# A change to a kernel

A Trainium2 kernel in raw Bass. Each change is traced through the code before it is run; then its result is given, and at the end why.

## The inputs

From the reference program:

~~~python
kernel_name = 'mk_xattn_ffn_d1_seqx_r4_6f6e0c'
~~~

The reference program's inputs, by name, type and shape:

~~~text
x: float32 [8, 512, 512]
ctx_512: float32 [8, 1601, 128]
L0_xattn_Wq: float32 [512, 512]
L0_xattn_Wkv_expand: float32 [1024, 128]
L0_xattn_Wout: float32 [512, 512]
L0_ffn_router_w: float32 [4096, 512]
L0_ffn_router_b: float32 [4096]
L0_ffn_expert_w: float32 [8, 512, 512]
L0_ffn_expert_b: float32 [8, 512]
~~~

## The kernel

This version passes the check below. Parts that the changes do not touch are left out, as marked.

~~~python
from contextlib import ExitStack
import concourse.bass as bass
from concourse import mybir
ALU = mybir.AluOpType
ACT = mybir.ActivationFunctionType
F32 = mybir.dt.float32
F32R = mybir.dt.float32r
BF16 = mybir.dt.bfloat16
AX_X = mybir.AxisListType.X
P = 128
B, S, H = 8, 512, 512
NH, HD = 16, 32
KC = H // P
QB = S // P
HC = P // HD
NE, O = 8, 512
ND = NE - 1
NT = B * S // P
NB = B * KC
# ... lines 20 to 22 left out
STACK = 3 * HD
SHIFT_ROWS = 2
STACK_DMAS = 3 * HC // 2
SCALE = float(HD) ** -0.5
EPS = 1e-5
MASKED = -1e30
BIAS_PARTS = 3
def build(nc, x, ctxT, wqT, wkvT, woT, routerT, router_b, expertT, expert_b, out):
    ctx = ExitStack()
    with ctx:
# ... lines 33 to 49 left out
        ident = keep("ident", [P, P], F32)
# ... lines 51 to 59 left out
        zero = keep("zero", [P, 1], F32)
        turn = keep("turn", [P, 1], F32)
        att = Place(keep.at)
        wq_h = att("wq_h", [P, KC, H], F32R)
        wq_l = att("wq_l", [P, KC, H], F32R)
        wkv_h = att("wkv_h", [P, 2 * H], F32R)
        wkv_l = att("wkv_l", [P, 2 * H], F32R)
        xt = att("xt", [P, QB, H], F32)
        xnT_h = att("xnT_h", [P, KC, S], F32R)
        xnT_l = att("xnT_l", [P, KC, S], F32R)
        ctx_raw = att("ctx_raw", [P, S], F32)
        ctx_h = att("ctx_h", [P, S], F32R)
        ctx_l = att("ctx_l", [P, S], F32R)
        early = (att.at - keep.at) // (4 * KC * O)
        v_sb = att("v_sb", [P, QB, H], F32)
        qk = att("qk", [P, 4, S], F32R)
        QH, QL, KH, KL = range(4)
        qk_st = [att(f"qk_st{i}", [P, 2, HC, S], F32R) for i in range(KC)]
        pT_at = att.at
        pT = [att(f"pT{kb}", [P, HC, S - kb * P], F32) for kb in range(QB)]
        pT_end = att.at
# ... lines 81 to 91 stand in the diff
        wo_h = att("wo_h", [P, KC, H], F32R)
        wo_l = att("wo_l", [P, KC, H], F32R)
        xr = att("xr", [P, 2, H], F32)
        raw = Place(pT_at)
        wq_raw = raw("wq_raw", [P, KC, H], F32)
        wkv_raw = raw("wkv_raw", [P, 2 * H], F32)
        wo_raw = raw("wo_raw", [P, KC, H], F32)
        ffn = Place(keep.at)
        raw_at = ffn.at
        w_l = ffn("w_l", [P, NE, KC, O], F32R)
        w_raw = ffn("w_raw", [P, NE, KC, O], F32, at=raw_at)
        w_h = ffn("w_h", [P, NE, KC, O], F32R)
        w_h_end = ffn.at
        xb = [ffn(f"xb{i}", [P, H], F32) for i in range(2)]
        hT = [ffn(f"hT{i}", [P, 2, KC, P], F32R) for i in range(2)]
        hT_h = [hT[i][:, 0] for i in range(2)]
        hT_l = [hT[i][:, 1] for i in range(2)]
        slot = 4 * KC * O
        hole_l = raw_at + slot * ND
        hole_h = raw_at + slot * (NE + ND)
        ev_b = ffn("ev_b", [P, 3, O], F32, at=hole_l)
# ... lines 113 to 148 left out
        pairs = [ctx.enter_context(nc.psum_tensor(f"pair{i}", [P, 2, 512], F32)) for i in range(2)]
        ps = [ctx.enter_context(nc.psum_tensor(f"ps{i}", [P, 512], F32)) for i in range(4, 8)]
        s_ps = pairs[0]
# ... lines 152 to 155 left out
        r_ps = d_ps[0:HC * QB, 0:P]
# ... lines 157 to 162 left out
        names = """
            const_z const_one const_mask wkv_in wq_in wo_in w_hi w_lo x_in ctx_in ln_st ln_var ln_rs ln_nm ln_nb xn_ok xT_mm xT_hi xT_lo ctx_split q_mm q_hi q_lo
            k_mm k_hi k_lo stacked0 stacked1 st_ones v_mm v_ok scores negmax turned nm_hi nm_lo rows_in shifted exps causal added pv summed
# ... lines 166 to 232 left out
        def over_batches(eng, body, epilogue):
            body(0, True, True, True)
            with eng.Fori(1, B - 2) as b:
                body(b, False, True, True)
            body(B - 2, False, True, False)
            body(B - 1, False, False, False)
            epilogue()
        block = ctx.enter_context(nc.Block())
        @block.sync
        def _(sp):
            sp.dma_start(xt[:], x[0:S, :].rearrange("(i p) h -> p i h", p=P)).then_inc(s["x_in"], 16)
# ... lines 244 to 247 left out
            def rows(n, c):
                sp.wait_ge(s["nm_hi"], n + 1)
                sp.wait_ge(s["nm_lo"], n + 1)
                for k, part in enumerate((nm_h, nm_l)):
                    row = slice(STACK + k, STACK + k + 1)
                    sp.dma_start(f32(qk_st[c][row, 0].rearrange("p h (i q) -> p (h i) q", q=P)),
                                 f32(part[0:HC * QB, :])).then_inc(s["rows_in"], 16)
            def stack(n, c):
# ... lines 256 to 259 left out
                for pair in range(2):
                    for g, (q, k) in enumerate(((QH, KH), (QL, KH), (QH, KL))):
                        for hh in (2 * pair, 2 * pair + 1):
                            sp.dma_start(f32(qk_st[c][g * HD:(g + 1) * HD, :, hh]),
                                         f32(qk[hh * HD:(hh + 1) * HD, q:k + 1:k - q]))\
                                .then_inc(s[f"stacked{pair}"], 16)
            def tokens(ap, b):
                return ap[b * S:(b + 1) * S, :].rearrange("(i p) h -> p i h", p=P)
# ... lines 268 to 270 left out
            def block(ap, b, i):
                return ap[b * S + i * P:b * S + (i + 1) * P, :]
# ... lines 273 to 280 left out
            def body(b, first, more, further):
                for c in range(KC):
                    n = b * KC + c
                    if c == 0 and more:
                        sp.wait_ge(s["ctx_split"], (b + 1) * 2)
                        sp.dma_start(ctx_raw[:], ctxT[(b + 1) * P:(b + 2) * P, :]).then_inc(s["ctx_in"], 16)
                    if not first:
                        if c == 0:
                            load_residual(b - 1, 0)
                            load_residual(b - 1, 1)
                        elif c == 1:
                            store_sum(b - 1, 0)
                            load_residual(b - 1, 2)
                        elif c == 2:
                            store_sum(b - 1, 1)
                            load_residual(b - 1, 3)
                            store_sum(b - 1, 2)
                        else:
                            store_sum(b - 1, 3)
                    if more or c < KC - 1:
                        rows(n + 1, (c + 1) % KC)
                    if more or c == 0:
                        stack(n + AHEAD, (c + AHEAD) % KC)
                    if c == 0 and further:
                        load_x(b + 2)
                    if not more and c == 0:
                        sp.wait_ge(s["q_mm"], NB)
                        sp.wait_ge(s["k_mm"], NB)
                        sp.wait_ge(s["v_mm"], B * QB)
                        sp.dma_start(bias_raw[0:ND, :], router_b[1:NE, :]).then_inc(s["bias_in"], 16)
                        sp.dma_start(bias_zero_row[0:ND, :], router_b[0:1, :].broadcast_to([ND, O]))\
                            .then_inc(s["bias_in"], 16)
                        sp.dma_start(w_raw[:, EARLY], r_v[:, 0]).then_inc(s["diff0_in"], 16)
                        for e in range(1, EARLY - 1):
                            sp.dma_start(w_raw[:, e - 1], r_v[:, e]).then_inc(s[f"diff{e}_in"], 16)
                    if not more and c == 1:
                        for e in range(EARLY - 1, EARLY + 1):
                            sp.dma_start(w_raw[:, e - 1], r_v[:, e]).then_inc(s[f"diff{e}_in"], 16)
# ... lines 319 to 322 left out
            def epilogue():
                load_residual(B - 1, 0)
                load_residual(B - 1, 1)
                for i in range(2, QB):
                    sp.wait_ge(s["o_lo"], NB - QB + i)
                    sp.dma_start(o_sb[i - 1][:], block(x, B - 1, i)).then_inc(s[f"xr_in{i % 2}"], 16)
                sp.wait_ge(s["shifted"], NB * UNITS)
                load_block(0, 0, "xb_in")
                load_block(1, 1, "xb_in")
                sp.wait_ge(s["bias_zero"], 1)
                for k in range(BIAS_PARTS):
                    sp.wait_ge(s["bias_split"], k + 1)
                    sp.dma_start(bias_rows[k * ND:(k + 1) * ND, :], bias_parts[k][0:ND, :])\
                        .then_inc(s["bias_put"], 16)
                sp.wait_ge(s["summed"], NB)
                sp.dma_start(w_zero[:], r_v[:, 0]).then_inc(s["base_in"], 16)
                sp.wait_ge(s["fw_diff"], EARLY)
                sp.dma_start(w_raw[:, 5], r_v[:, 6]).then_inc(s["diff6_in"], 16)
                sp.wait_ge(s["bias_put"], 16 * BIAS_PARTS)
                sp.dma_start(w_raw[:, 6], r_v[:, 7]).then_inc(s["diff7_in"], 16)
                for i in range(QB):
                    sp.wait_ge(s["x1_ok"], (B - 1) * QB + i + 1)
                    sp.dma_start(block(x1, B - 1, i), last_sum(i)).then_inc(s[f"x1_out{i % 2}"], 16)
                for k in range(2):
                    sp.wait_ge(s[f"x1_out{k}"], B * QB // 2 * 16)
# ... lines 348 to 354 left out
            for b in range(B):
                body(b, b == 0, b < B - 1, b < B - 2)
            epilogue()
# ... lines 358 to 415 left out
            with sp.Fori(0, NT // 2 - 1) as pair:
                t = pair * 2
# ... lines 418 to 421 left out
        def _(pe):
# ... lines 423 to 426 left out
            def norm_turn(g, i, bank):
                pe.wait_ge(s["xn_ok"], g + 1)
                for k in range(KC):
                    mm = pe.transpose(j_ps[bank][:, k * P:(k + 1) * P], xt[:, i, k * P:(k + 1) * P], ident[:])
                mm.then_inc(s["xT_mm"], 1)
            def queries(n, c, k):
# ... lines 433 to 436 left out
                mm = three(pe, j_ps[1][:], wq_h[:, k, cols], wq_l[:, k, cols], xnT_h[:, k, :], xnT_l[:, k, :],
                           k == 0, k == KC - 1)
                if k == KC - 1:
                    mm.then_inc(s["q_mm"], 1)
# ... lines 441 to 446 left out
            def values(kb):
                rows = slice(kb * P, (kb + 1) * P)
                three(pe, j_ps[0][:], ctx_h[:, rows], ctx_l[:, rows], wkv_h[:, H:2 * H], wkv_l[:, H:2 * H],
                      True, True)\
                    .then_inc(s["v_mm"], 1)
            def project_out(b, i, c, bank):
                rows = slice(i * P, (i + 1) * P)
                if i == 0:
                    pe.wait_ge(s["o_hi"], b * KC + c + 1)
                    pe.wait_ge(s["o_lo"], b * KC + c + 1)
                mm = three(pe, j_ps[bank][:], oT_h[:, c, rows], oT_l[:, c, rows], wo_h[:, c, :], wo_l[:, c, :],
                           c == 0, c == KC - 1)
                if c == KC - 1:
                    mm.then_inc(s["wo_mm"], 1)
            def scores(n, c, v):
                u = n * UNITS + v
                i, pair = block_of(v), v % 2
                w = (i + 1) * P
                if v < 2:
                    pe.wait_ge(s[f"stacked{pair}"], (n + 1) * (16 * STACK_DMAS))
                if some(u):
# ... lines 468 to 477 stand in the diff
                if some(n - 1):
                    pe.wait_ge(s["o_ok"], n - 1)
                pe.transpose(r_ps, nmax[:, c % 2, :], ident[:]).then_inc(s["turned"], 1)
            def shifted_scores(n, c, v, final=False):
                u = n * UNITS + v
                dst = s_ps if final and v % 2 else e_ps
                kb, pair = v // 2, v % 2
                w = S - kb * P
                if v == 0:
                    pe.wait_ge(s["rows_in"], (n + 1) * (16 * SHIFT_ROWS))
                if final and v:
                    if v >= 2:
                        pe.wait_ge(s["exps"], u - 1)
                elif some(u):
                    pe.wait_ge(s["exps"], u)
                for j in range(2):
                    hh = 2 * pair + j
                    mm = pe.matmul(dst[:, j, 0:w], qk_st[c][0:STACK + SHIFT_ROWS, 1, hh, kb * P:(kb + 1) * P],
                                   qk_st[c][0:STACK + SHIFT_ROWS, 0, hh, kb * P:S], start=True, stop=True)
                mm.then_inc(s["shifted"], 1)
            def values_of(n, c, b, kb):
# ... lines 499 to 503 left out
                for hh in range(HC):
                    h = c * HC + hh
                    mm = pe.matmul(o_ps[hh * HD:(hh + 1) * HD, kb * P:S], v_sb[:, kb, h * HD:(h + 1) * HD],
                                   pT[kb][:, hh, :], start=(kb == 0), stop=(kb == QB - 1),
                                   tile_position=(0, hh * HD), skip_group_check=True)
                if kb > 0:
                    mm.then_inc(s["pv"], 1)
            def first_sums(n, turned):
# ... lines 512 to 514 left out
                for hh in range(HC):
                    mm = pe.matmul(d_ps[hh * HD:(hh + 1) * HD, 0:P], ones[:], pT[0][:, hh, 0:P],
                                   start=True, stop=True, tile_position=(0, hh * HD), skip_group_check=True)
                mm.then_inc(s["pv"], 1)
            def other_sums(n):
                pe.wait_ge(s["added"], (n + 1) * ADDS)
                for hh in range(HC):
                    mm = pe.matmul(d_ps[hh * HD:(hh + 1) * HD, P:S], ones[:], acc[:, hh, :],
                                   start=True, stop=True, tile_position=(0, hh * HD), skip_group_check=True)
                mm.then_inc(s["summed"], 1)
            def last_group(kb):
                n, c, b = NB - 1, KC - 1, B - 1
# ... lines 527 to 530 left out
                for hh in range(HC):
                    h = c * HC + hh
                    pe.matmul(last_o_ps[hh * HD:(hh + 1) * HD, kb * P:S], v_sb[:, kb, h * HD:(h + 1) * HD],
                              pT[kb][:, hh, :], start=(kb == 0), stop=(kb == QB - 1),
                              tile_position=(0, hh * HD), skip_group_check=True)
                for hh in range(HC):
                    mm = pe.matmul(last_d_ps[hh * HD:(hh + 1) * HD, kb * P:S], ones[:], pT[kb][:, hh, :],
                                   start=(kb == 0), stop=(kb == QB - 1), tile_position=(0, hh * HD),
                                   skip_group_check=True)
                mm.then_inc(s["summed" if kb == QB - 1 else "pv"], 1)
            def finish_group(n, c, b):
                values_of(n, c, b, QB - 2)
                values_of(n, c, b, QB - 1)
                other_sums(n)
            pe.wait_ge(s["const_one"], 1)
            for i in range(QB):
                if i >= 2:
                    freed("LNT", i - 2)
                norm_turn(i, i, i % 2)
            pe.wait_ge(s["w_hi"], 1)
            pe.wait_ge(s["w_lo"], 1)
            freed("LNT", QB - 2)
            keys(0, 0, 0)
            pe.wait_ge(s["w_hi"], 2)
            pe.wait_ge(s["w_lo"], 2)
            freed("LNT", QB - 1)
            for k in range(KC):
                queries(0, 0, k)
            freed("K", 0)
            keys(1, 0, 0)
# ... lines 561 to 567 stand in the diff
            freed("Q", 1)
            for k in range(KC):
                queries(2, 2, k)
            freed("K", 1)
            keys(2, 0, 0)
            for v in range(LEAD):
                scores(1, 1, v)
            pe.wait_ge(s["st_ones"], KC)
            pe.wait_ge(s["w_hi"], 3)
            pe.wait_ge(s["w_lo"], 3)
            def body(b, first, more, further):
                last = not more
                held = [("K", b * KC + AHEAD - 1), ("Q", b * KC + AHEAD - 1)]
                def take(bank, task, k):
                    freed(*held[bank])
                    held[bank] = (task, k)
                for c in range(KC):
                    n = b * KC + c
                    ahead = more or c == 0
                    def project(v):
                        i, chunk = out_block(c, v)
                        if chunk == 0:
# ... lines 590 to 629 left out
            def epilogue():
                last_group(QB - 1)
                pe.wait_ge(s["exps"], NB * UNITS)
                for i in range(QB):
                    for c in range(KC - 1):
                        project_last(i, c)
                turn_block(0, 0)
                for i in range(QB):
                    project_last(i, KC - 1)
            def project_last(i, c):
                rows = slice(i * P, (i + 1) * P)
                if i == 0:
                    pe.wait_ge(s["o_hi"], (B - 1) * KC + c + 1)
                    pe.wait_ge(s["o_lo"], (B - 1) * KC + c + 1)
                mm = three(pe, l_ps[i], oT_h[:, c, rows], oT_l[:, c, rows], wo_h[:, c, :], wo_l[:, c, :],
                           c == 0, c == KC - 1)
                if c == KC - 1:
                    mm.then_inc(s["wo_mm"], 1)
            def turn_block(t, i):
# ... lines 649 to 653 left out
                for k in range(KC):
                    mm = pe.transpose(h_ps[:, k * P:(k + 1) * P], xb[i][:, k * P:(k + 1) * P], ident[:])
                mm.then_inc(s["hT_mm"], 1)
            over_batches(pe, body, epilogue)
            pe.wait_ge(s["sel_ok"], BIAS_PARTS)
            pe.wait_ge(s["bias_put"], 16 * BIAS_PARTS)
            def route(t, i, more, loading):
                pe.wait_ge(s["hT_hi"], t + 1)
                pe.wait_ge(s["hT_lo"], t + 1)
                for k in range(ND):
                    if loading:
                        pe.wait_ge(s["fw_hi"], k + 1)
                        pe.wait_ge(s["fw_lo"], k + 1)
                        if k < QB:
                            pe.wait_ge(s["x1_ok"], (B - 1) * QB + k + 1)
# ... lines 669 to 672 left out
                    for c in range(KC):
                        mm = three(pe, bank, hT_h[i][:, c], hT_l[i][:, c], w_h[:, k, c, :], w_l[:, k, c, :],
                                   False, c == KC - 1)
                    mm.then_inc(s["lg_mm"], 1)
# ... lines 677 to 680 left out
            with pe.Fori(1, NT // 2 - 1) as pair:
                t = pair * 2
# ... lines 683 to 686 left out
            def turn_c(t, i):
# ... lines 688 to 690 left out
                pe.transpose(c_ps[:, 0:P], c_pad[i][:], ident[:]).then_inc(s["cT_mm"], 1)
# ... lines 692 to 696 left out
            def experts(t, i, pair, more, loading):
                if loading:
                    turn_c(t, i)
                pe.wait_ge(s[f"hT_in{i}"], (pair + 1) * 16)
                if not loading:
                    weigh_biases(t, i)
                for e in range(NE):
# ... lines 704 to 713 left out
                    for k in range(KC):
                        mm = three(pe, l_ps[e % 4], hT_h[i][:, k], hT_l[i][:, k], w_h[:, e, k, :],
                                   w_l[:, e, k, :], k == 0, k == KC - 1)
                    mm.then_inc(s["y_mm"], 1)
# ... lines 718 to 725 left out
            with pe.Fori(1, NT // 2 - 1) as pair:
                for i in range(2):
                    experts(pair * 2 + i, i, pair, True, False)
# ... lines 729 to 731 left out
        def _(act):
# ... lines 733 to 752 left out
            def hi_shift(n):
# ... lines 754 to 756 left out
                act.activation(nm_h[0:HC * QB, :], r_ps, ACT.Copy).then_inc(s["nm_hi"], 1)
# ... lines 758 to 782 left out
            def body(b, first, more, further):
                last = not more
                for c in range(KC):
                    n = b * KC + c
                    ahead = more or c == 0
                    for v in range(UNITS):
                        u = n * UNITS + v
                        kb, pair = v // 2, 2 * (v % 2)
                        src = s_ps if last and c == KC - 1 and v % 2 else e_ps
                        if v == TURN and (more or c < KC - 1):
                            hi_shift(n + 1)
                        act.wait_ge(s["shifted"], u + 1)
                        if some(n):
                            act.wait_ge(s["pv"], (n - 1) * QB + kb + 1)
                            act.wait_ge(s["added"], (n - 1) * ADDS + max(v - 1, v % 2 + 1))
                        act.activation(pT[kb][:, pair:pair + 2, :], src[:, :, 0:S - kb * P], ACT.Exp, bias=zero[:])\
                            .then_inc(s["exps"], 1)
                        if c == 0 and v in VALUE:
                            kv = VALUE[v]
                            act.wait_ge(s["v_mm"], b * QB + kv + 1)
                            if some(b):
                                act.wait_ge(s["pv"], (b * KC - 1) * QB + kv + 1)
                            act.activation(v_sb[:, kv, :], j_ps[0][:], ACT.Copy).then_inc(s["v_ok"], 1)
                        if QUERY.get(v) == KC - 1 and ahead:
                            hi_of(n + AHEAD, QH, "q", 1)
                        if c == 0 and more:
                            for i in TURNED.get(v, ()):
                                turned_tokens((b + 1) * QB + i, i, i % 2)
                        if v == KEY and ahead:
                            hi_of(n + AHEAD, KH, "k", key_bank(c))
                        if (c, v) in SPLIT and not (first and c == 0) and not (last and (c, v) == SPLIT_LATE):
                            d = SPLIT[c, v]
                            hi_outputs(n - c + d, d % KC, b if d >= 0 else b - 1)
                        if c == 2 and v in (1, 2, 3, 4) and further:
                            norm_tokens((b + 2) * QB + v - 1, v - 1)
            def epilogue():
                hi_outputs(NB - 2, KC - 2, B - 1)
                for k in range(4):
                    hi_router(k)
                hi_outputs(NB - 1, KC - 1, B - 1)
                hi_block(0, 0)
                for k in range(4, ND):
                    hi_router(k)
# ... lines 826 to 831 left out
            over_batches(act, body, epilogue)
            def firsts(t, group):
# ... lines 834 to 844 left out
                for j, e in enumerate(es):
                    now = at + len(es) + 2 * j
                    act.wait_ge(s["first_step"], now)
                    act.activation(junk[:], over[j][:], ACT.Sign, accum_out=sign_sum[:, i, e:e + 1])\
                        .then_inc(s["first_step"], 1)
                    act.wait_ge(s["first_step"], now + 1)
                    act.activation(over[j][:], over[j][:], ACT.Tanh, scale=0.5,
                                   accum_out=tanh_sum[:, i, e:e + 1]).then_inc(s["first_step"], 1)
# ... lines 853 to 862 left out
            def tanh_gap(t):
# ... lines 864 to 868 left out
                act.activation(w2[:], gap, ACT.Tanh, scale=0.5, accum_out=th_sum[:, t % 2:t % 2 + 1])\
# ... lines 870 to 879 left out
            def copy_logits(t, k):
                act.wait_ge(s["lg_mm"], t * ND + k + 1)
                if t == 0 and k == 6:
                    act.wait_ge(s["x1_out0"], B * QB // 2 * 16)
                    act.wait_ge(s["x1_out1"], B * QB // 2 * 16)
# ... lines 885 to 958 left out
        def _(dve):
# ... lines 960 to 976 left out
                    dve.wait_ge(s["x_in"], (b + 1) * 16)
                statistics(b * QB + i, i, xt[:, i, :], "ln")
                mean_variance(b * QB + i, i, "ln")
            def norm_block(i):
                normed(i, i, xt[:, i, :], xt[:, i, :], "ln", "xn_ok")
            def turned_tokens(g, i, bank):
                dve.wait_ge(s["xT_hi"], g + 1)
                cols = slice(i * P, (i + 1) * P)
                dve.tensor_tensor(xnT_l[:, :, cols], j_ps[bank][:].rearrange("p (k q) -> p k q", k=KC),
                                  f32(xnT_h[:, :, cols]), ALU.subtract).then_inc(s["xT_lo"], 1)
            def lo_of(n, part, name, bank):
                dve.wait_ge(s[name + "_hi"], n + 1)
                full, hi = j_ps[bank], f32(qk[:, part - 1])
                if name == "q":
                    dve.scalar_tensor_tensor(qk[:, part], full[:], SCALE, hi, ALU.mult, ALU.subtract)\
                        .then_inc(s["q_lo"], 1)
                else:
                    dve.tensor_tensor(qk[:, part], full[:], hi, ALU.subtract).then_inc(s["k_lo"], 1)
            def maxima(n, c, v):
                u = n * UNITS + v
                i, pair = block_of(v), v % 2
# ... lines 998 to 1006 stand in the diff
                    dve.wait_ge(s["rows_in"], n * (16 * SHIFT_ROWS))
                rows = slice(0, HC * QB)
                dve.tensor_tensor(nm_l[rows, :], r_ps, f32(nm_h[rows, :]), ALU.subtract).then_inc(s["nm_lo"], 1)
            def reciprocals(n, c, v, sums=d_ps):
                if v == SUMMED:
                    dve.wait_ge(s["summed"], n + 1)
                    before = n - (0, 3, 3, 2)[c]
                    if some(before):
                        dve.wait_ge(s["o_lo"], before)
                cols = slice(*DIVIDED[v])
                dve.reciprocal(o_sb[OUT_BUF[c]][:, cols], sums[:, cols]).then_inc(s["recips"], 1)
            def scaled(n, c, totals=o_ps):
                dve.wait_ge(s["recips"], (n + 1) * len(DIVIDED))
                o = o_sb[OUT_BUF[c]]
                dve.tensor_tensor(o[:], totals[:], o[:], ALU.mult).then_inc(s["o_ok"], 1)
            def residual(b, i, bank):
                dve.wait_ge(s[f"xr_in{i % 2}"], (b * (QB // 2) + i // 2 + 1) * 16)
                dve.wait_ge(s["wo_mm"], b * QB + i + 1)
                dve.tensor_tensor(xr[:, i % 2, :], j_ps[bank][:], xr[:, i % 2, :], ALU.add).then_inc(s["x1_ok"], 1)
            def residual_last(i):
                dve.wait_ge(s[f"xr_in{i % 2}"], ((B - 1) * (QB // 2) + i // 2 + 1) * 16)
                dve.wait_ge(s["wo_mm"], (B - 1) * QB + i + 1)
                dve.tensor_tensor(last_sum(i), l_ps[i], last_sum(i), ALU.add).then_inc(s["x1_ok"], 1)
            for i in range(QB):
                block_statistics(0, i)
            norm_block(0)
            norm_block(1)
            lo_weight(0, wkv_l, wkv_raw, wkv_h)
            for i in range(2, QB):
                turned_tokens(i - 2, i - 2, i % 2)
                norm_block(i)
            lo_weight(1, wq_l, wq_raw, wq_h)
            turned_tokens(2, 2, 0)
            turned_tokens(3, 3, 1)
            lo_of(0, KL, "k", 0)
            lo_of(0, QL, "q", 1)
# ... lines 1043 to 1048 stand in the diff
            for i in range(QB):
                block_statistics(1, i)
            lo_of(2, QL, "q", 1)
            lo_of(2, KL, "k", 0)
            for v in range(LEAD):
                maxima(1, 1, v)
            def body(b, first, more, further):
                last = not more
                for c in range(KC):
                    n = b * KC + c
                    ahead = more or c == 0
                    for v in range(UNITS):
                        if v == TURN and (more or c < KC - 1):
                            lo_shift(n + 1)
                        if c == 0 and more:
                            for i in TURNED.get(v, ()):
                                turned_tokens((b + 1) * QB + i, i, i % 2)
                        if c in (1, 2) and not first and v % QB == QB - 1:
                            residual(b - 1, out_block(c, v)[0], 0)
                        g, vv = target(c, v)
                        if more or c + g < KC:
                            maxima(n + g, (c + g) % KC, vv)
                        if not (first and c == 0):
                            if v in DIVIDED:
                                reciprocals(n - 1, (c - 1) % KC, v)
                            if v == 4:
                                scaled(n - 1, (c - 1) % KC)
                        if QUERY.get(v) == KC - 1 and ahead:
                            lo_of(n + AHEAD, QL, "q", 1)
                        if v == KEY and ahead:
                            lo_of(n + AHEAD, KL, "k", key_bank(c))
                        if c == 1 and v >= QB and further:
                            block_statistics(b + 2, v - QB)
                        if last and (c, v) in BIAS_STEPS:
                            split_bias(BIAS_STEPS.index((c, v)))
                        if last and (c, v) in PREPARED:
                            diff_router(PREPARED.index((c, v)))
# ... lines 1086 to 1092 left out
            def epilogue():
                dve.wait_ge(s["shifted"], NB * UNITS)
                dve.memset(bias_rows[:], 0.0).then_inc(s["bias_zero"], 1)
                stats2(0, 0)
                mean_variance(0, 0, "ln2")
                lo_router(0)
                norm2(0, 0)
                for v in DIVIDED:
                    reciprocals(NB - 1, KC - 1, v, last_d_ps)
                scaled(NB - 1, KC - 1, last_o_ps)
                lo_router(1)
                lo_block(0, 0)
                residual_last(0)
                residual_last(1)
                residual_last(2)
                residual_last(3)
                lo_router(2)
                stats2(1, 1)
                mean_variance(1, 1, "ln2")
                lo_router(3)
                norm2(1, 1)
                for k in range(4, ND):
                    lo_router(k)
# ... lines 1116 to 1122 left out
            def norm2(t, i):
                normed(t, i, xb[i][:], xb[i][:], "ln2", "hn_ok")
            def lo_router(e):
                dve.wait_ge(s["fw_hi"], e + 1)
                dve.tensor_tensor(w_l[:, e], w_raw[:, e], f32(w_h[:, e]), ALU.subtract).then_inc(s["fw_lo"], 1)
            def split_bias(step):
                rows = slice(0, ND)
                raw = bias_raw[rows, :]
                part = [p[rows, :] for p in bias_parts]
                if step == 0:
                    dve.wait_ge(s["bias_in"], 32)
                    dve.tensor_tensor(raw, raw, bias_zero_row[rows, :], ALU.subtract).then_inc(s["bias_diff"], 1)
                elif step == 1:
                    dve.wait_ge(s["bias_diff"], 1)
                    dve.tensor_copy(part[0], raw).then_inc(s["bias_split"], 1)
                elif step == 2:
                    dve.wait_ge(s["bias_split"], 1)
                    dve.tensor_tensor(raw, raw, part[0], ALU.subtract).then_inc(s["bias_rest_ok"], 1)
                elif step == 3:
                    dve.wait_ge(s["bias_rest_ok"], 1)
                    dve.tensor_copy(part[1], raw).then_inc(s["bias_split"], 1)
# ... lines 1144 to 1150 stand in the diff
                lg = logits[t % 2]
                at = t * STEPS
                if piece == 0:
                    dve.wait_ge(s[f"lg_in{t % 2}"], (t // 2 + 1) * 16)
                    dve.tensor_tensor(tree[:, 2:5], lg[:, 0:3], lg[:, 3:6], ALU.max)
                    dve.tensor_tensor(tree[:, 6:9], lg[:, 0:3], lg[:, 3:6], ALU.min)
                    if t:
                        dve.wait_ge(s["th_ok"], t)
                    dve.tensor_scalar(tree[:, 5], lg[:, 6], 0.0, None, ALU.max)
                    dve.tensor_scalar(tree[:, 9], lg[:, 6], 0.0, None, ALU.min).then_inc(s["top"], 1)
                elif piece == 1:
                    dve.wait_ge(s["top"], at + 1)
                    dve.tensor_tensor(tree[:, 0:2], tree[:, 2:4], tree[:, 4:6], ALU.max)
                    dve.tensor_tensor(tree[:, 2:4], tree[:, 2:4], tree[:, 4:6], ALU.min).then_inc(s["top"], 1)
                    dve.tensor_tensor(tree[:, 6:8], tree[:, 6:8], tree[:, 8:10], ALU.max).then_inc(s["top"], 1)
                else:
                    dve.wait_ge(s["top"], at + 3)
                    dve.tensor_tensor(tree[:, 4], tree[:, 0], tree[:, 1], ALU.min)
                    dve.tensor_tensor(tree[:, 6:8], tree[:, 6:8], tree[:, 2:4], ALU.max).then_inc(s["top"], 1)
                    dve.wait_ge(s["top"], at + 4)
                    dve.tensor_tensor(tree[:, 8:10], tree[:, 0:7:6], tree[:, 1:8:6], ALU.max).then_inc(s["top"], 1)
# ... lines 1172 to 1181 left out
            def finish_c(t, i, step):
                if step == 0:
                    dve.tensor_scalar(c_taken[:, i, NE - 1:NE], th_sum[:, i:i + 1], -0.5, 0.5 * O, ALU.mult, ALU.add)\
                        .then_inc(s["c_half"], 1)
                    dve.wait_ge(s["first_step"], (t + 1) * FIRSTS)
                    dve.tensor_tensor(c_first[:, 1:NE], tanh_sum[:, i, 1:NE], sign_sum[:, i, 1:NE], ALU.add)\
# ... lines 1188 to 1193 left out
                elif step == 2:
                    dve.wait_ge(s["c_half"], t * 4 + 3)
                    dve.scalar_tensor_tensor(c_all[:, t, 1:NE], c_first[:, 1:NE],
                                             0.5, c_diff[:, 1:NE], ALU.mult, ALU.add, accum_out=c_rest[:])\
                        .then_inc(s["c_half"], 1)
                else:
                    dve.wait_ge(s["c_half"], (t + 1) * 4)
                    dve.tensor_scalar(c_all[:, t, 0:1], c_rest[:], -1.0, float(O),
                                      ALU.mult, ALU.add).then_inc(s["c_ok"], 1)
            def weigh(t, e):
                i = t % 2
                at = t * COUNTS
                if e < NE - 1:
# ... lines 1207 to 1212 left out
                    dve.scalar_tensor_tensor(taken_ps[(e + 1) % 2], counted, 0.0, taken_ps[e % 2],
                                             ALU.is_equal, ALU.add).then_inc(s["count"], 1)
                if e == 1:
                    dve.wait_ge(s["w2_ok"], t + 1)
                if e:
                    dve.wait_ge(s["count"], at + e + 1)
                    dve.scalar_tensor_tensor(scrap[:, e % 2, :], taken_ps[e % 2], 1.0, w2[:], ALU.min,
                                             ALU.mult, accum_out=c_taken[:, i, e - 1:e]).then_inc(s["c_sum"], 1)
# ... lines 1221 to 1265 left out
            def expert(t, e):
                i = t % 2
                if e == 0:
                    dve.wait_ge(s[f"xe_in{i}"], (t // 2 + 1) * 16)
                    dve.wait_ge(s["cb_mm"], t + 1)
                    dve.tensor_tensor(xb[i][:], b_ps[:], xb[i][:], ALU.add).then_inc(s["acc"], 1)
                dve.wait_ge(s["y_mm"], t * NE + e + 1)
                dve.wait_ge(s["acc"], t * (NE + 1) + e + 1)
                dve.scalar_tensor_tensor(xb[i][:], l_ps[e % 4], c_now[i][:, e:e + 1], xb[i][:], ALU.mult,
                                         ALU.add).then_inc(s["acc"], 1)
            dve.wait_ge(s["pad_z"], 3)
            dve.wait_ge(s["c_ok"], 1)
            put_c(0, 0)
            for e in range(5):
                lo_expert(e)
            for t in range(NT):
                pieces = expert_pieces(t)
                for e in range(NE):
                    expert(t, e)
                    if t == 0 and e < 3:
                        lo_expert(5 + e)
                    if e == 0 and t + 1 < NT:
                        dve.wait_ge(s["c_ok"], t + 2)
                        put_c(t + 1, (t + 1) % 2)
                    if e in (1, 3, 5) and e // 2 < len(pieces):
                        post(*pieces[e // 2])
# ... lines 1292 to 1298 stand in the diff
            pool.memset(eps[:], EPS).then_inc(s["const_z"], 1)
            pool.memset(zero[:], 0.0).then_inc(s["const_z"], 1)
            pool.memset(ones[:], 1.0).then_inc(s["const_z"], 1)
# ... lines 1302 to 1308 stand in the diff
            def split_context(b):
                pool.wait_ge(s["ctx_in"], (b + 1) * 16)
                if some(b * KC):
                    pool.wait_ge(s["k_mm"], b * KC)
                    pool.wait_ge(s["v_mm"], b * QB)
                pool.tensor_tensor(ctx_h[:], ctx_raw[:], zero[:].broadcast_to([P, S]), ALU.add).then_inc(s["ctx_split"], 1)
# ... lines 1315 to 1324 stand in the diff
                    pool.memset(f32(st[rows, 1]), 1.0).then_inc(s["st_ones"], 1)
            def lo_outputs(n, c):
                pool.wait_ge(s["o_hi"], n + 1)
                pool.tensor_tensor(oT_l[:, c, :], o_sb[OUT_BUF[c]][:], f32(oT_h[:, c, :]), ALU.subtract)\
                    .then_inc(s["o_lo"], 1)
            def deviation(g, slot, name):
                pool.wait_ge(s[name + "_var"], g + 1)
                if some(g + 1 - SLOTS[name]):
                    pool.wait_ge(s[NORMED[name]], g + 1 - SLOTS[name])
                r = rstd[:, slot:slot + 1]
                pool.tensor_tensor(r, moments[:, slot, 1:2], eps[:], ALU.add).then_inc(s[name + "_rs"], 1)
                pool.wait_ge(s[name + "_rs"], g * 2 + 1)
                pool.tensor_tensor(r, r, minus_half[:], ALU.pow).then_inc(s[name + "_rs"], 1)
            def offset(t, i, name, out):
                pool.wait_ge(s[name + "_rs"], (t + 1) * 2)
                pool.tensor_tensor(out[:, i:i + 1], moments[:, i, 0:1], rstd[:, i:i + 1], ALU.mult)\
                    .then_inc(s[name + "_nm"], 1)
                pool.wait_ge(s[name + "_nm"], t + 1 - SLOTS[name])
                pool.tensor_tensor(out[:, i:i + 1], out[:, i:i + 1], minus_one[:], ALU.mult)\
                    .then_inc(s[name + "_nb"], 1)
            split_context(0)
            for i in range(QB):
# ... lines 1347 to 1353 left out
            def add(n, v):
                kb, pair = v // 2, 2 * (v % 2)
                at = n * ADDS + v - 2
                heads = slice(pair, pair + 2)
                if kb == 1:
                    if some(n):
                        pool.wait_ge(s["summed"], n)
                    pool.tensor_tensor(acc[:, heads, :], pT[0][:, heads, P:S], pT[1][:, heads, :], ALU.add)\
                        .then_inc(s["added"], 1)
                else:
                    pool.wait_ge(s["added"], at - 1)
                    cols = slice((kb - 1) * P, S - P)
                    pool.tensor_tensor(acc[:, heads, cols], acc[:, heads, cols], pT[kb][:, heads, :], ALU.add)\
                        .then_inc(s["added"], 1)
            def hide_future(u, kb, v):
                pool.wait_ge(s["exps"], u + 1)
                pair = 2 * (v % 2)
                diag = pT[kb][:, pair:pair + 2, 0:P]
                pool.affine_select(out=diag, in_=diag, compare_op=ALU.is_ge, fill=0.0, base=0,
# ... lines 1373 to 1375 left out
            def body(b, first, more, further):
                for c in range(KC):
                    n = b * KC + c
                    for v in range(UNITS):
                        hide_future(n * UNITS + v, v // 2, v)
                        if v >= 2 and n < NB - 1:
                            pool.wait_ge(s["causal"], n * UNITS + v + 1)
                            add(n, v)
                        if v == 0 and c == 1 and more:
                            split_context(b + 1)
                        if not more and (c, v) in SELECTED:
                            select_bias(SELECTED.index((c, v)))
                        if (c, v) in SPLIT and not (first and c == 0) and (more or (c, v) != SPLIT_LATE):
                            d = SPLIT[c, v]
                            lo_outputs(n - c + d, d % KC)
                        if c == 1 and v >= QB and further:
                            scales(b + 2, v - QB)
            SELECTED = ((1, 0), (1, 2), (1, 4), (2, 0))
            def select_bias(step):
                if step == 0:
                    for pair in range(2):
                        pool.wait_ge(s[f"stacked{pair}"], NB * (16 * STACK_DMAS))
                    pool.memset(bias_sel[:], 0.0).then_inc(s["sel_z"], 1)
                else:
# ... lines 1400 to 1402 left out
                    pool.affine_select(out=bias_sel[:], in_=bias_sel[:], compare_op=ALU.not_equal, fill=1.0,
                                       base=(1 - step) * ND, pattern=[[-1, ND], [0, P]], channel_multiplier=1)\
                        .then_inc(s["sel_ok"], 1)
            def epilogue():
                lo_outputs(NB - 2, KC - 2)
                deviation(0, 0, "ln2")
                lo_outputs(NB - 1, KC - 1)
            for b in range(B):
                body(b, b == 0, b < B - 1, b < B - 2)
            epilogue()
# ... lines 1413 to 1446 left out
def kernel(x, ctx_512, L0_xattn_Wq, L0_xattn_Wkv_expand, L0_xattn_Wout, L0_ffn_router_w, L0_ffn_router_b,
# ... lines 1448 to 1451 left out
    arrays = {
        "x": np.asarray(x).reshape(B * S, H),
        "ctxT": np.asarray(ctx_512)[:, :S, :].transpose(0, 2, 1).reshape(B * P, S),
# ... lines 1455 to 1466 left out
    out = nc.dram_tensor(_OUT, (B * S, H), F32, kind="ExternalOutput").ap()
    build(nc, *args, out)
    r = run_bass_kernel_spmd(nc, [arrays], core_ids=[0])
    return np.asarray(r.results[0][_OUT]).reshape(B, S, H)
~~~

## The check

Each version is built for the chip and then run in the instruction-level simulator with its race detector on. The run must end, and the outputs must be finite and agree with the reference within bounds. A version can fail by a data race, a semaphore race, a deadlock, NaN or inf, wrong values, a read of memory that it has not written, or a refusal by the build. The simulator fills memory that was never written with NaN and refuses most reads of bytes that still belong to an earlier tile.

## Change 1, to the kernel above

~~~diff
--- before.py
+++ after.py
@@ -81,11 +81,9 @@
         nmax = att("nmax", [P, 2, HC * QB], F32)
         nm_h = att("nm_h", [P, P], F32R)
         nm_l = att("nm_l", [P, P], F32R)
-        ident_r = att("ident_r", [P, P], F32R)
-        mask_r = att("mask_r", [P, P], F32R)
+        future = att("future", [P, S], F32)
         ones = att("ones", [P, HD], F32)
         acc = att("acc", [P, HC, S - P], F32)
-        mask_raw = att("mask_raw", [P, P], F32, at=att.at - 4 * HC * (S - P))
         o_sb = [att(f"o_sb{i}", [P, S], F32) for i in range(3)]
         oT_h = att("oT_h", [P, KC, S], F32R)
         oT_l = att("oT_l", [P, KC, S], F32R)
@@ -468,10 +466,8 @@
                     pe.wait_ge(s["negmax"], u)
                 for j in range(2):
                     hh = 2 * pair + j
-                    pe.matmul(s_ps[:, j, 0:w], qk_st[c][0:STACK, 0, hh, i * P:w], qk_st[c][0:STACK, 1, hh, 0:w],
-                              start=True, stop=False)
-                for j in range(2):
-                    mm = pe.matmul(s_ps[:, j, i * P:w], ident_r[:], mask_r[:], start=False, stop=True)
+                    mm = pe.matmul(s_ps[:, j, 0:w], qk_st[c][0:STACK, 0, hh, i * P:w], qk_st[c][0:STACK, 1, hh, 0:w],
+                                   start=True, stop=True)
                 mm.then_inc(s["scores"], 1)
             def turn_maxima(n, c):
                 pe.wait_ge(s["negmax"], (n + 1) * UNITS)
@@ -561,7 +557,6 @@
             freed("Q", 0)
             for k in range(KC):
                 queries(1, 1, k)
-            pe.wait_ge(s["const_mask"], 3)
             for v in range(UNITS):
                 scores(0, 0, v)
             turn_maxima(0, 0)
@@ -998,9 +993,12 @@
                 dve.wait_ge(s["scores"], u + 1)
                 if v == 0 and some(n - 1):
                     dve.wait_ge(s["turned"], n - 1)
-                at = 2 * pair * QB + i
-                dve.tensor_reduce(nmax[:, c % 2, at:at + QB + 1:QB], s_ps[:, :, 0:(i + 1) * P], AX_X, ALU.max, negate=True)\
-                    .then_inc(s["negmax"], 1)
+                for j in range(2):
+                    at = (2 * pair + j) * QB + i
+                    row = s_ps[:, j, 0:(i + 1) * P]
+                    op = dve.tensor_tensor_reduce(row, row, future[:, S - (i + 1) * P:S], -1.0, -MASKED, ALU.add, ALU.min,
+                                                  accum_out=nmax[:, c % 2, at:at + 1])
+                op.then_inc(s["negmax"], 1)
             def lo_shift(n):
                 dve.wait_ge(s["nm_hi"], n + 1)
                 if some(n * (16 * SHIFT_ROWS)):
@@ -1043,6 +1041,7 @@
             lo_weight(2, wo_l, wo_raw, wo_h)
             lo_of(1, KL, "k", 0)
             lo_of(1, QL, "q", 1)
+            dve.wait_ge(s["const_mask"], 1)
             for v in range(UNITS):
                 maxima(0, 0, v)
             lo_shift(0)
@@ -1144,7 +1143,9 @@
                 else:
                     dve.wait_ge(s["bias_split"], 2)
                     dve.tensor_tensor(part[2], raw, part[1], ALU.subtract).then_inc(s["bias_split"], 1)
-            over_batches(dve, body, epilogue)
+            for b in range(B):
+                body(b, b == 0, b < B - 1, b < B - 2)
+            epilogue()
             for k in range(2):
                 dve.wait_ge(s[f"x1_out{k}"], B * QB // 2 * 16)
             def best_two(t, piece):
@@ -1292,7 +1293,7 @@
         @block.gpsimd
         def _(pool):
             pool.memset(ident[:], 0.0).then_inc(s["const_z"], 1)
-            pool.memset(mask_raw[:], 0.0).then_inc(s["const_z"], 1)
+            pool.memset(future[:], 0.0).then_inc(s["const_z"], 1)
             pool.memset(minus_half[:], -0.5).then_inc(s["const_z"], 1)
             pool.memset(minus_one[:], -1.0).then_inc(s["const_z"], 1)
             pool.memset(half[:], 0.5).then_inc(s["const_z"], 1)
@@ -1302,7 +1303,8 @@
             pool.wait_ge(s["const_z"], 8)
             pool.affine_select(out=ident[:], in_=ident[:], compare_op=ALU.not_equal, fill=1.0, base=0,
                                pattern=[[-1, P]], channel_multiplier=1).then_inc(s["const_one"], 1)
-            pool.affine_select(out=mask_raw[:], in_=mask_raw[:], compare_op=ALU.is_ge, fill=MASKED, base=0,
+            diagonal = future[:, S - P:S]
+            pool.affine_select(out=diagonal, in_=diagonal, compare_op=ALU.is_ge, fill=MASKED, base=0,
                                pattern=[[-1, P]], channel_multiplier=1).then_inc(s["const_mask"], 1)
             pool.wait_ge(s["const_one"], 1)
             pool.wait_ge(s["const_mask"], 1)
@@ -1315,10 +1317,8 @@
                 pool.wait_ge(s["ctx_split"], b * 2 + 1)
                 pool.tensor_tensor(ctx_l[:], ctx_raw[:], f32(ctx_h[:]), ALU.subtract).then_inc(s["ctx_split"], 1)
             def constants():
-                pool.tensor_tensor(ident_r[:], ident[:], zero[:].broadcast_to([P, P]), ALU.add).then_inc(s["const_mask"], 1)
-                pool.tensor_tensor(mask_r[:], mask_raw[:], zero[:].broadcast_to([P, P]), ALU.add).then_inc(s["const_mask"], 1)
                 rows = slice(STACK, STACK + SHIFT_ROWS)
-                pool.wait_ge(s["const_mask"], 3)
+                pool.wait_ge(s["ln_rs"], 2 * QB)
                 for k, st in enumerate(qk_st):
                     if some(k):
                         pool.wait_ge(s["st_ones"], k)
~~~

### Trace

1. The diff, hunk by hunk.
   - Layout: `ident_r`, `mask_r` (512 B each per partition) and `mask_raw` (an overlay on `acc`) go; `future` [P, S] F32 (2048 B) comes.
   - `scores`: one matmul per head with `stop=True`; the two mask matmuls go. Banks `s_ps[:, 0]` and `s_ps[:, 1]`, semaphore `scores`.
   - PE prologue: `pe.wait_ge(s["const_mask"], 3)` goes.
   - `maxima`: one `tensor_reduce` becomes two `tensor_tensor_reduce`, written in place in PSUM, with `accum_out` in `nmax`; one `negmax` increment.
   - DVE prologue: new wait `const_mask` 1.
   - DVE main loop: `over_batches` becomes a Python loop.
   - Pool: `memset(future)` replaces `memset(mask_raw)`; `affine_select` works on the last P columns of `future`.
   - `constants`: two copies go, and its wait becomes `ln_rs` 2*QB.

2. Space and layout. Offsets from `keep.at`: `pT_end` is 157696, `nmax` ends at 157824, `nm_h` and `nm_l` at 158848. Formerly `mask_r` ended at 159872; now `future` ends at 160896. Everything from `ones` on moves up by 1024 B, and `xr` ends at 210176 instead of 209152. The sizes of most `keep` tensors are in left-out lines, so the total cannot be formed. The Trainium skill's SBUF page gives about 208 KiB usable after the descriptor scratch, so about 2,700 B would be left for `keep` at that limit. `ident` takes 512 B of it. This stays a residual risk of refusal.

3. Do overlays break through the shift? `early` is 55296 // 8192 = 6, before the change point. `raw` starts at `pT_at` and needs 8192 + 4096 + 8192 = 20480 B, ending exactly at `pT_end`, also before it. In `ffn`, `w_h` ends at 131072, `xb` at 135168, `hT` at 143360, all below `future`. Further `ffn` places are left out. The old `mask_raw` shared bytes with `acc`; `future` owns its bytes within `att`, which it must, since `maxima` reads it in every batch.

4. Who writes `future` before the first read? Pool does `memset(future)` with `const_z`, then `wait_ge(const_z, 8)`, then `affine_select` with `const_mask` +1. The count of `const_z` is unchanged, one memset swapped for one. DVE waits for `const_mask` 1 before `maxima(0, 0, 0)`. That wait also covers columns 0..383, because Pool passed `const_z` 8 before issuing the select. The select touches only 384..511, and no later printed writer exists.

5. Is the mask aligned? For i=0, `w` = 128 and the slice is `future[:, 384:512]`: just the diagonal block. For i=2, `w` = 384 and the slice is 128:512: 256 zeros and then the block, at row columns 256..383, equal to the old `i * P:w`. For i=3 the slice is 0:512, block at 384..511. Queries are the stationary operand, so partition p is the query; the select keeps p - col >= 0 and fills -1e30 elsewhere. This is the same triangle as before.

6. The arithmetic. With scale -1.0, initial value `-MASKED` = 1e30, `add` then `min`: the result is min(1e30, min of -(s + mask)) = -max over visible keys. Masked elements give about +1e30 and lose, since the diagonal key is always visible. The old `negate=True` gave the same value. No inf: 1e30 fits fp32. The masked row is then unused; `shifted_scores` recomputes from `qk_st` and future keys are cleared by `hide_future`.

7. Operand legality. DVE reads one PSUM tensor and one SBUF tensor, which meets the Trainium skill's PSUM rule of at most one PSUM tensor input. The PSUM write is fp32 at full word size, and the accumulator goes to SBUF F32. All operands start at partition 0, so no quadrant difference arises. In and out have the same pattern, and a PSUM operand excludes the 2-port mode that breaks overlapping operands.

8. `nmax` columns. For pair=1, i=2: j=0 gives at = 2*4+2 = 10, j=1 gives 14. Formerly `10:15:4`, the same two. Over eight units all 16 columns are written. `turn_maxima` waits for `negmax` (n+1)*8, and each `maxima` still increments once. Reuse of the slot `c % 2` waits for `turned` n-1 before the first op.

9. Does the single increment cover the j=0 op? It reads and writes bank `s_ps[:, 0]`, and PE overwrites that bank after `negmax` u. The increment sits on the later op j=1 of the same queue. The skill calls the VectorE queue strict FIFO and describes the next op starting after the pipe empties. `best_two` piece 1 uses the same pattern for two ops with a consumer behind one increment. The two ops share no bytes, so neither needs a wait on the other.

10. Bank conflicts. PE writes `s_ps` for unit u only once `negmax` reaches u, and DVE starts at `scores` u+1. In the last group `shifted_scores(..., final=True)` writes `s_ps`, but that group's `rows_in` chain passes through `negmax` NB*8, `turned`, `nm_hi` and `nm_lo`, so the DVE writes are over.

11. PSUM bits: each head's matmul is alone in its bank with `start=True`, `stop=True`. The DVE write leaves the bits alone, and the next `start=True` overwrites. The first matmul has no increment; PE matmuls complete in program order.

12. The removed PE wait. Did it protect anything else? `scores` reads rows 0:96 of `qk_st`, protected by `stacked`. The ones in rows 96:98 are protected by `wait_ge(s["st_ones"], KC)` before the loop.

13. `constants` waits for `ln_rs` 8. Each `deviation` gives 2, so four must be issued before it on Pool itself. The call lies in left-out lines 1347-1353; if it came before the fourth deviation Pool would stop. The value 2*QB matches a place after the first four-block loop. No printed line shows otherwise.

14. DVE unrolling. b=0: T,T,T. b=1..5: F,T,T, matching `Fori(1, 6)`. b=6: F,T,F. b=7: F,F,F, then `epilogue()` once. Same calls; the wait values become plain integers, as on `sp` and `pool`. `some()` already takes integers in the prologue.

15. Weighing. No printed line leads to a failure. The riskiest new access is the in-place DVE write of `s_ps`, closed by `pe.wait_ge(s["negmax"], u)` with the increment on the second op. Remaining risks are the unseen `keep` total, the operand order of the new instruction and the unseen call of `constants`. The forecast is a pass.

Verdict before the run: it passes the check (chance of passing: 77 in 100).

### Result

The version passed the check. It also gave the right result on a Trainium2 chip.

## Why change 1 passed

A near version failed with a data race:

~~~text
RaceCondition: Serialization hazard (Pool instruction with Q7 core 6 writing SBUF partitions 96-111 then Pool instruction with Q7 core 0 writing SBUF partitions 96-111): the earlier instruction is Pool instruction #25 and engine Pool is only synchronized with Pool instructions through #24 when the current instruction issues; two Q7 cores both reading, or both writing, the same 16 SBUF partitions at the same time can corrupt data and hang the Pool engine (seen on trn2 hardware). Make the Pool engine wait for the earlier instruction's completion before it issues the current one.
Earlier instruction:
[cut]
~~~

From that version to this one:

~~~diff
--- before.py
+++ after.py
@@ -1319,4 +1319,5 @@
             def constants():
                 rows = slice(STACK, STACK + SHIFT_ROWS)
+                pool.wait_ge(s["ln_rs"], 2 * QB)
                 for k, st in enumerate(qk_st):
                     if some(k):
~~~

The riskiest place is `constants`. It writes `f32(st[rows, 1])` with `rows = slice(STACK, STACK + SHIFT_ROWS)`, partitions 96 and 97. For that operand Q7 core 0 serves the block from partition 96, while in a Pool instruction starting at partition 0 core 6 serves 96-111. Program order on Pool does not hold one core back for another. The Trainium skill's GPSIMD page says so for reads of another core's writes; the message extends it to two writes and gives the deciding rule.

Before the change, two full-width copies raised `const_mask`, and `pool.wait_ge(s["const_mask"], 3)` made Pool wait for them. The change removes both, so the preceding work is likely the `deviation` calls, whose last instruction writes `r` with `ALU.pow` and raises `ln_rs`. Each of the four gives 2, so `pool.wait_ge(s["ln_rs"], 2 * QB)` waits for 8, all of them. Later memsets in the loop wait on `st_ones`.

The near version differs only by that line. Its message names core 6 then core 0 on partitions 96-111, with Pool synchronized through #24 and not #25. Instruction #25 is likely that last `pow`; the message text printed does not name it.

The trace in hindsight. The forecast was right. The trace missed the real risk: step 13 took the `ln_rs` wait only as a possible stop of Pool and never asked what the removed `const_mask` 3 wait had ordered between Q7 cores. Step 12 looked at the PE wait alone. One sentence of step 9 is false as written: the two ops do share bytes, since both read the same slice of `future`; neither touches bytes that the other writes, so its conclusion that neither needs a wait on the other stands. Steps 2, 3 and 13 rested on left-out lines, and step 6 assumed the operand order of `tensor_tensor_reduce`. The pass settles the space and the place of the `constants` call, and it rules out a grossly wrong value from the new reduce.

To carry over. When a change removes Pool instructions together with a wait before a Pool write that starts at another partition, check that Pool still waits for the completion of the preceding Pool instruction whose 16-partition blocks fall to other Q7 cores.
